# First hand-synchronised version of a fused cross-attention, layer-norm and top-2 mixture-of-experts kernel

A Trainium2 kernel in raw Bass, reviewed for correctness before it was run.

## The reference

~~~python
import numpy as np
import jax
import jax.numpy as jnp
def _softmax(x, axis=-1):
    return jax.nn.softmax(x, axis=axis)
def _gelu(x):
    return jax.nn.gelu(x, approximate=True)
def _silu(x):
    return jax.nn.silu(x)
def _sigmoid(x):
    return jax.nn.sigmoid(x)
def _layernorm(x, axis=-1, eps=1e-05):
    m = jnp.mean(x, axis=axis, keepdims=True)
    v = jnp.var(x, axis=axis, keepdims=True)
    return (x - m) / jnp.sqrt(v + eps)
def _scatter_add(tgt, idx, src, axis=0):
    return tgt.at[idx].add(src)
def _segment_sum(src, seg, n):
    return jax.ops.segment_sum(src, seg, n)
kernel_name = 'mk_xattn_ffn_d1_seqx_r8_33f476'
def setup_inputs(seed: int=0):
    np.random.seed(seed)
    _w = jnp.asarray
    def _rec_inputs():
        import jax
        import jax.numpy as jnp
        _rk = jax.random.key(seed)
        x = -0.0002928 + 1 * jax.random.normal(jax.random.fold_in(_rk, 1), (2, 256, 128), jnp.float32)
        _lenS = 256 - jax.random.randint(jax.random.fold_in(_rk, 7), (2,), 0, max(1, 256 // 4) + 1, jnp.int32)
        _lenS2 = 512 - jax.random.randint(jax.random.fold_in(_rk, 8), (2,), 0, max(1, 512 // 4) + 1, jnp.int32)
        _ctx_1024P = jax.random.normal(jax.random.fold_in(_rk, 11), (2, 16, 128), jnp.float32)
        _ctx_1024c = jax.random.dirichlet(jax.random.fold_in(_rk, 511), 0.3 * jnp.ones((16,), jnp.float32), (2, 512))
        _ctx_1024t = jnp.einsum('bsk,bkd->bsd', _ctx_1024c, _ctx_1024P)
        _ctx_1024t = _ctx_1024t * jax.lax.rsqrt(jnp.mean(jnp.square(_ctx_1024t)) + 1e-12) * 0.953939
        ctx_1024 = -1.39393e-06 + 0.999914 * (_ctx_1024t + 0.3 * jax.random.normal(jax.random.fold_in(_rk, 611), (2, 512, 128), jnp.float32))
        return (x, ctx_1024)
    x, ctx_1024 = _rec_inputs()
    def _L0_xattn_setup():
        import jax, jax.numpy as jnp
        import numpy as np
        B, S, D, DV = (1, 512, 128, 128)
        key = jax.random.key(seed)
        kq, kk, kv, ks, kp = jax.random.split(key, 5)
        return {'q': jax.random.normal(kq, (B, S, D), dtype=jnp.float32), 'k': jax.random.normal(kk, (B, S, D), dtype=jnp.float32), 'v': jax.random.normal(kv, (B, S, DV), dtype=jnp.float32), 'scale_factor': jax.random.normal(ks, (1,), dtype=jnp.float32), 'dropout_p': jax.random.uniform(kp, (1,), dtype=jnp.float32)}
    _L0_xattn_all = _L0_xattn_setup()
    _L0_xattn_in = {k: v for k, v in _L0_xattn_all.items() if k in ('scale_factor', 'dropout_p')}
    del _L0_xattn_all
    def _L0_ffn_setup():
        import jax, jax.numpy as jnp
        import numpy as np
        TOP_K = 2
        EPS = 1e-05
        def layer_norm(x, g, b):
            mu = jnp.mean(x, axis=-1, keepdims=True)
            var = jnp.mean(jnp.square(x - mu), axis=-1, keepdims=True)
            return (x - mu) * jax.lax.rsqrt(var + EPS) * g + b
        key = jax.random.key(seed)
        ks = jax.random.split(key, 12)
        B, S, D, F, E = (2, 256, 128, 512, 8)
        std = 0.02
        return {'x': jax.random.normal(ks[0], (B, S, D), jnp.float32), 'g1': jnp.ones((D,), jnp.float32), 'be1': jnp.zeros((D,), jnp.float32), 'mix_w': jax.random.normal(ks[1], (D, D), jnp.float32) * std, 'mix_b': jnp.zeros((D,), jnp.float32), 'g2': jnp.ones((D,), jnp.float32), 'be2': jnp.zeros((D,), jnp.float32), 'router_w': jax.random.normal(ks[2], (D, E), jnp.float32) * std, 'w1': jax.random.normal(ks[3], (E, D, F), jnp.float32) * std, 'b1': jnp.zeros((E, F), jnp.float32), 'w2': jax.random.normal(ks[4], (E, F, D), jnp.float32) * std, 'b2': jnp.zeros((E, D), jnp.float32)}
    _L0_ffn_all = _L0_ffn_setup()
    _L0_ffn_in = {k: v for k, v in _L0_ffn_all.items() if k in ('g1', 'be1', 'mix_w', 'mix_b', 'g2', 'be2', 'router_w', 'w1', 'b1', 'w2', 'b2')}
    del _L0_ffn_all
    return {'x': x, 'ctx_1024': ctx_1024, 'L0_xattn_scale_factor': _L0_xattn_in['scale_factor'], 'L0_xattn_dropout_p': _L0_xattn_in['dropout_p'], 'L0_ffn_g1': _L0_ffn_in['g1'], 'L0_ffn_be1': _L0_ffn_in['be1'], 'L0_ffn_mix_w': _L0_ffn_in['mix_w'], 'L0_ffn_mix_b': _L0_ffn_in['mix_b'], 'L0_ffn_g2': _L0_ffn_in['g2'], 'L0_ffn_be2': _L0_ffn_in['be2'], 'L0_ffn_router_w': _L0_ffn_in['router_w'], 'L0_ffn_w1': _L0_ffn_in['w1'], 'L0_ffn_b1': _L0_ffn_in['b1'], 'L0_ffn_w2': _L0_ffn_in['w2'], 'L0_ffn_b2': _L0_ffn_in['b2']}
def reference(x, ctx_1024, L0_xattn_scale_factor, L0_xattn_dropout_p, L0_ffn_g1, L0_ffn_be1, L0_ffn_mix_w, L0_ffn_mix_b, L0_ffn_g2, L0_ffn_be2, L0_ffn_router_w, L0_ffn_w1, L0_ffn_b1, L0_ffn_w2, L0_ffn_b2):
    import jax
    import jax.numpy as jnp
    def _L0_xattn_ref(q, k, v, scale_factor, dropout_p):
        import jax, jax.numpy as jnp
        import numpy as np
        B, S, D, DV = (1, 512, 128, 128)
        b, s, d = q.shape
        step = s // 4
        scale = q[:, ::step].reshape(b, -1)
        qk = jnp.einsum('bsd,btd->bst', q, k)
        scaled_qk = qk * scale[:, None, :]
        softmax_qk = jax.nn.softmax(scaled_qk, axis=-1)
        return jnp.einsum('bst,btv->bsv', softmax_qk, v)
    def _L0_ffn_ref(x, g1, be1, mix_w, mix_b, g2, be2, router_w, w1, b1, w2, b2):
        import jax, jax.numpy as jnp
        import numpy as np
        TOP_K = 2
        EPS = 1e-05
        def layer_norm(x, g, b):
            mu = jnp.mean(x, axis=-1, keepdims=True)
            var = jnp.mean(jnp.square(x - mu), axis=-1, keepdims=True)
            return (x - mu) * jax.lax.rsqrt(var + EPS) * g + b
        res = x
        n = layer_norm(x, g1, be1)
        x = res + n + (n @ mix_w + mix_b)
        res = x
        n = layer_norm(x, g2, be2)
        B, S, D = n.shape
        E = w1.shape[0]
        flat = n.reshape(-1, D)
        probs = jax.nn.softmax(flat @ router_w, axis=-1)
        topw, topi = jax.lax.top_k(probs, TOP_K)
        combine = jnp.sum(jax.nn.one_hot(topi, E, dtype=flat.dtype) * topw[..., None], axis=1)
        h = jax.nn.silu(jnp.einsum('td,edf->tef', flat, w1) + b1)
        y = jnp.einsum('tef,efd->ted', h, w2) + b2
        out = jnp.einsum('te,ted->td', combine, y)
        return res + out.reshape(B, S, D)
    x = x + _L0_xattn_ref(_layernorm(x, axis=-1), ctx_1024, ctx_1024, L0_xattn_scale_factor, L0_xattn_dropout_p)
    x = x + _L0_ffn_ref(_layernorm(x, axis=-1), L0_ffn_g1, L0_ffn_be1, L0_ffn_mix_w, L0_ffn_mix_b, L0_ffn_g2, L0_ffn_be2, L0_ffn_router_w, L0_ffn_w1, L0_ffn_b1, L0_ffn_w2, L0_ffn_b2)
    return x
_drawn_inputs = setup_inputs
def setup_inputs(seed=0):
    import zlib
    import numpy as np
    out = dict(_drawn_inputs(seed))
    spreads = {'L0_ffn_g1': (1.0, 0.2),
     'L0_ffn_be1': (0.0, 0.1),
     'L0_ffn_mix_b': (0.0, 0.269),
     'L0_ffn_g2': (1.0, 0.6),
     'L0_ffn_be2': (0.0, 0.8),
     'L0_ffn_b1': (0.0, 0.8),
     'L0_ffn_b2': (0.0, 0.8)}
    factors = {'L0_ffn_router_w': 8.0, 'L0_ffn_w1': 8.0, 'L0_ffn_w2': 8.0}
    for name, (base, spread) in spreads.items():
        noise = np.random.default_rng([zlib.crc32(name.encode()), seed]).standard_normal(out[name].shape)
        drawn = base * np.exp(spread * noise) if base else spread * noise
        out[name] = jnp.asarray(drawn.astype(out[name].dtype))
    for name, factor in factors.items():
        out[name] = (out[name] * factor).astype(out[name].dtype)
    return out
~~~

## The kernel

A first version; none has passed the check yet.

The kernel computes the whole layer in one launch with hand-placed semaphores: layer norm, cross-attention with scaled keys, a mixing projection, and an eight-expert top-2 feed-forward. The third layer norm of the reference is folded into the second by algebra, the residual `n` is folded into the mixing weight as `mixwi`, and reciprocal square roots are done on VectorE by a bit guess and Newton steps. Expert matmuls use float32r high and low parts in three products to keep near-fp32 accuracy. Eight PSUM banks rotate between phases, and the expert loop is a software pipeline over TensorE, ScalarE, VectorE and GpSimd.

~~~python
from contextlib import ExitStack
import concourse.bass as bass
from concourse import mybir
F32 = mybir.dt.float32
F32R = mybir.dt.float32r
I32 = mybir.dt.int32
ALU = mybir.AluOpType
ACT = mybir.ActivationFunctionType
AX_X = mybir.AxisListType.X
P = 128
EPS = 1e-5
TOP_K = 2
RSQRT_GUESS = float(0x5F3759DF)
NEWTON_STEPS = 3
def xattn_moe_kernel(nc: bass.Bass, x, ctx_kv, g1, be1, mix_w, mix_b, g2, be2, router_w, w1, b1, w2, b2, out):
    B, S, D = x.shape
    SK = ctx_kv.shape[1]
    E, _, F = w1.shape
    T = B * S // P
    TB = S // P
    KC = SK // P
    FC = F // P
    N = B * S
    STEP = S // 4
    assert D == P and KC == 4 and N == 512 and B == 2
    NCH = E * FC
    H_BANKS = 3
    H_BUFS = 4
    LAG = 3
    ROWS = NCH + 4
    x_tok = x.rearrange("b (n p) d -> p (b n) d", p=P)
    out_tok = out.rearrange("b (n p) d -> p (b n) d", p=P)
    kv_tok = ctx_kv.rearrange("b (n p) d -> b p n d", p=P)
    w1_view = w1.rearrange("e d f -> d e f")
    w2_view = w2.rearrange("e (c p) d -> p e c d", p=P)
    weight_rows = nc.dram_tensor("weight_rows", [E, N], F32, kind="Internal").ap()
    with ExitStack() as stack:
        def sb(name, shape, dt=F32):
            return stack.enter_context(nc.sbuf_tensor(name, shape, dt))
        def sem(name):
            return stack.enter_context(nc.semaphore(name))
        bank = [stack.enter_context(nc.psum_tensor(f"bank{i}", [P, 512], F32)) for i in range(8)]
        qT_ps, const_ps, kT_ps = [bank[0], bank[1]], bank[2], [bank[3], bank[4]]
        score_ps = [bank[5], bank[6], bank[7], bank[0]]
        pT_ps = [(bank[1], bank[2]), (bank[3], bank[4]), (bank[5], bank[6]), (bank[7], bank[0])]
        attn_ps = [bank[1], bank[3], bank[5], bank[7]]
        n1T_ps, mix_ps = [bank[2], bank[4]], [bank[6], bank[1], bank[3], bank[0]]
        n2T_ps, logit_ps = [bank[5], bank[7]], bank[2]
        hid_ps, y_ps = [bank[6], bank[1], bank[3]], [bank[0], bank[4]]
        rowsT_ps, b2_ps, outT_ps = bank[5], bank[7], [bank[2], bank[5]]
        ident = sb("ident", [P, P])
        xs = sb("xs", [P, T, D])
        kv = sb("kv", [P, B, KC, D])
        const_rows = sb("const_rows", [ROWS, P])
        const_cols = sb("const_cols", [P, ROWS])
        mixw = sb("mixw", [P, D])
        mixwi = sb("mixwi", [P, D])
        mixb = sb("mixb", [P, D])
        routw = sb("routw", [P, E])
        b2s = sb("b2s", [E, D])
        w1s = sb("w1s", [P, E, F])
        w2s = sb("w2s", [P, E, FC, D])
        w1h = sb("w1h", [P, E, F], F32R)
        w1l = sb("w1l", [P, E, F], F32R)
        w2h = sb("w2h", [P, E, FC, D], F32R)
        w2l = sb("w2l", [P, E, FC, D], F32R)
        stats = sb("stats", [P, T, 6])
        meanvar = sb("meanvar", [P, T, 2])
        var_eps = sb("var_eps", [P, 8])
        half_bits = sb("half_bits", [P, 8], I32)
        newton = sb("newton", [P, 8])
        rstd = sb("rstd", [P, 8])
        qn = sb("qn", [P, T, D])
        qT = sb("qT", [P, N])
        ks = sb("ks", [P, B, KC, D])
        kT = sb("kT", [P, B, SK])
        negmax = sb("negmax", [P, T])
        probs = sb("probs", [P, T, SK])
        probsum = sb("probsum", [P, T])
        probrec = sb("probrec", [P, T])
        pT = sb("pT", [P, T, SK])
        x1 = sb("x1", [P, T, D])
        z = sb("z", [P, T, D])
        zb = sb("zb", [P, T, D])
        u1 = sb("u1", [P, T, D])
        n1T = sb("n1T", [P, N])
        x2 = sb("x2", [P, T, D])
        u2 = sb("u2", [P, T, D])
        resid = sb("resid", [P, T, D])
        n2T = sb("n2T", [P, N])
        n2h = sb("n2h", [P, N], F32R)
        n2l = sb("n2l", [P, N], F32R)
        negtop = sb("negtop", [P, T])
        lshift = sb("lshift", [P, T, E])
        gate = sb("gate", [P, T, 2 * E])
        gate_rest = sb("gate_rest", [P, T, 2 * E])
        gate_sum = sb("gate_sum", [P, T])
        gate_rec = sb("gate_rec", [P, T])
        top8 = sb("top8", [P, T, 8])
        wanted = sb("wanted", [P, T, 8])
        picked = sb("picked", [P, T, E])
        weight = sb("weight", [P, T, E])
        weightT = sb("weightT", [E, N])
        weight_all = sb("weight_all", [P, E, N])
        hid = sb("hid", [P, H_BUFS, N])
        hidh = sb("hidh", [P, H_BUFS, N], F32R)
        hidl = sb("hidl", [P, H_BUFS, N], F32R)
        y_part = sb("y_part", [P, 2, N])
        acc = sb("acc", [P, N])
        result = sb("result", [P, T, D])
        warm = sb("warm", [P, 1])
        x_in, kv_in, out_done = sem("x_in"), [sem("kv_in0"), sem("kv_in1")], sem("out_done")
        rows_in, mixw_in, mixb_in, routw_in, b2_in = (sem(n) for n in ("rows_in", "mixw_in", "mixb_in", "routw_in", "b2_in"))
        w1_in = [sem(f"w1_in{e}") for e in range(E)]
        w2_in = [sem(f"w2_in{e}") for e in range(E)]
        zero_done, ident_ready, mixwi_ready, warm_set = (sem(n) for n in ("zero_done", "ident_ready", "mixwi_ready", "warm_set"))
        const_tp, const_ready = sem("const_tp"), sem("const_ready")
        dve_step = sem("dve_step")
        qn_ready, qT_tp, qT_ready, ks_ready, kT_tp, kT_ready = (sem(n) for n in ("qn_ready", "qT_tp", "qT_ready", "ks_ready", "kT_tp", "kT_ready"))
        score_ready, negmax_ready, prob_ready, pT_tp, pT_act, pT_dve, attn_ready, x1_ready = (
            sem(n) for n in ("score_ready", "negmax_ready", "prob_ready", "pT_tp", "pT_act", "pT_dve", "attn_ready", "x1_ready"))
        u1_ready, z_ready, zb_ready, u1_tp, n1T_ready, mix_ready, x2_ready = (
            sem(n) for n in ("u1_ready", "z_ready", "zb_ready", "u1_tp", "n1T_ready", "mix_ready", "x2_ready"))
        u2_ready, u2_tp, n2T_ready, n2h_ready, n2l_ready, resid_ready = (
            sem(n) for n in ("u2_ready", "u2_tp", "n2T_ready", "n2h_ready", "n2l_ready", "resid_ready"))
        logit_ready, lshift_ready, gate_ready, pads_ready, weight_ready, weightT_tp, weightT_ready = (
            sem(n) for n in ("logit_ready", "lshift_ready", "gate_ready", "pads_ready", "weight_ready", "weightT_tp", "weightT_ready"))
        rows_out, spread_in, b2_ready = sem("rows_out"), [sem(f"spread_in{e}") for e in range(E)], sem("b2_ready")
        w1h_ready, w2h_ready, w1l_ready, w2l_ready = (sem(n) for n in ("w1h_ready", "w2h_ready", "w1l_ready", "w2l_ready"))
        hid_mm, hid_ready, hidh_ready, hidl_ready, hid_used, y_part_ready, acc_ready = (
            sem(n) for n in ("hid_mm", "hid_ready", "hidh_ready", "hidl_ready", "hid_used", "y_part_ready", "acc_ready"))
        acc_tp, result_ready = sem("acc_tp"), sem("result_ready")
        block = stack.enter_context(nc.Block())
        @block.sync
        def _(sp):
            sp.dma_start(xs[:], x_tok).then_inc(x_in, 16)
            sp.dma_start(kv[:, 0], kv_tok[0]).then_inc(kv_in[0], 16)
            sp.dma_start(kv[:, 1], kv_tok[1]).then_inc(kv_in[1], 16)
            sp.dma_start(const_rows[0:NCH, :], b1.rearrange("e (c p) -> (e c) p", p=P)).then_inc(rows_in, 16)
            for i, v in enumerate((g1, be1, g2, be2)):
                sp.dma_start(const_rows[NCH + i:NCH + i + 1, :], v.rearrange("(o d) -> o d", o=1)).then_inc(rows_in, 16)
            sp.dma_start(mixw[:], mix_w).then_inc(mixw_in, 16)
            sp.dma_start(mixb[:], mix_b.partition_broadcast(P)).then_inc(mixb_in, 16)
            sp.dma_start(routw[:], router_w).then_inc(routw_in, 16)
            sp.dma_start(b2s[:], b2).then_inc(b2_in, 16)
            for e in range(E):
                sp.dma_start(w1s[:, e], w1_view[:, e]).then_inc(w1_in[e], 16)
                sp.dma_start(w2s[:, e], w2_view[:, e]).then_inc(w2_in[e], 16)
            sp.wait_ge(weightT_ready, 1)
            sp.dma_start(weight_rows, weightT[:]).then_inc(rows_out, 16)
            sp.wait_ge(rows_out, 16)
            for e in range(E):
                sp.dma_start(weight_all[:, e, :], weight_rows[e, :].partition_broadcast(P)).then_inc(spread_in[e], 16)
            for half in range(2):
                sp.wait_ge(result_ready, half + 1)
                sp.dma_start(out_tok[:, 2 * half:2 * half + 2], result[:, 2 * half:2 * half + 2]).then_inc(out_done, 16)
            sp.wait_ge(out_done, 32)
        @block.gpsimd
        def _(pool):
            nc.gpsimd.memset(ident[:], 0.0).then_inc(zero_done, 1)
            pool.wait_ge(zero_done, 1)
            nc.gpsimd.affine_select(out=ident[:], in_=ident[:], compare_op=ALU.not_equal, fill=1.0, base=0,
                                    pattern=[[-1, P]], channel_multiplier=1).then_inc(ident_ready, 1)
            pool.wait_ge(ident_ready, 1)
            pool.wait_ge(mixw_in, 16)
            nc.gpsimd.tensor_tensor(mixwi[:], mixw[:], ident[:], ALU.add).then_inc(mixwi_ready, 1)
            def low_parts(e):
                pool.wait_ge(w1h_ready, e + 1)
                nc.gpsimd.tensor_tensor(w1l[:, e], w1s[:, e], w1h[:, e].bitcast(F32), ALU.subtract).then_inc(w1l_ready, 1)
                pool.wait_ge(w2h_ready, e + 1)
                nc.gpsimd.tensor_tensor(w2l[:, e], w2s[:, e], w2h[:, e].bitcast(F32), ALU.subtract).then_inc(w2l_ready, 1)
            low_parts(0)
            pool.wait_ge(mixb_in, 16)
            for i in range(T):
                pool.wait_ge(z_ready, i + 1)
                nc.gpsimd.tensor_tensor(zb[:, i], z[:, i], mixb[:], ALU.add).then_inc(zb_ready, 1)
            low_parts(1)
            for i in range(T):
                pool.wait_ge(x2_ready, i + 1)
                nc.gpsimd.tensor_tensor(resid[:, i], x1[:, i], x2[:, i], ALU.add).then_inc(resid_ready, 1)
            for e in range(E):
                if e + 2 < E:
                    low_parts(e + 2)
                if 0 < e < E - 1:
                    pool.wait_ge(y_part_ready, e + 1)
                    pool.wait_ge(acc_ready, e)
                    nc.gpsimd.tensor_tensor(acc[:], acc[:], y_part[:, e % 2], ALU.add).then_inc(acc_ready, 1)
        @block.scalar
        def _(act):
            act.wait_ge(warm_set, 1)
            nc.scalar.activation(warm[:], warm[:], ACT.Exp)
            for b in range(B):
                act.wait_ge(qT_tp, b + 1)
                nc.scalar.copy(qT[:, b * S:(b + 1) * S], qT_ps[b][:, 0:S]).then_inc(qT_ready, 1)
            act.wait_ge(const_tp, 1)
            nc.scalar.copy(const_cols[:], const_ps[:, 0:ROWS]).then_inc(const_ready, 1)
            for b in range(B):
                act.wait_ge(kT_tp, b + 1)
                nc.scalar.copy(kT[:, b], kT_ps[b][:]).then_inc(kT_ready, 1)
            def half_pT(i):
                act.wait_ge(pT_tp, i + 1)
                nc.scalar.copy(pT[:, i, 0:256], pT_ps[i][0][:, 0:256]).then_inc(pT_act, 1)
            for i in range(T):
                act.wait_ge(negmax_ready, i + 1)
                nc.scalar.activation(probs[:, i], score_ps[i][:], ACT.Exp, bias=negmax[:, i:i + 1],
                                     accum_out=probsum[:, i:i + 1]).then_inc(prob_ready, 1)
                if i:
                    half_pT(i - 1)
            half_pT(T - 1)
            for b in range(B):
                act.wait_ge(u1_tp, b + 1)
                if b == 0:
                    act.wait_ge(const_ready, 1)
                cols = slice(b * S, (b + 1) * S)
                nc.scalar.activation(n1T[:, cols], n1T_ps[b][:, 0:S], ACT.Identity, bias=const_cols[:, NCH + 1:NCH + 2],
                                     scale=const_cols[:, NCH:NCH + 1]).then_inc(n1T_ready, 1)
            for b in range(B):
                act.wait_ge(u2_tp, b + 1)
                cols = slice(b * S, (b + 1) * S)
                nc.scalar.activation(n2T[:, cols], n2T_ps[b][:, 0:S], ACT.Identity, bias=const_cols[:, NCH + 3:NCH + 4],
                                     scale=const_cols[:, NCH + 2:NCH + 3]).then_inc(n2T_ready, 1)
            act.wait_ge(lshift_ready, 1)
            act.wait_ge(pads_ready, 1)
            nc.scalar.activation(gate[:, :, 0:E], lshift[:], ACT.Exp).then_inc(gate_ready, 1)
            def silu(n):
                act.wait_ge(hid_mm, n + 1)
                if n >= H_BUFS:
                    act.wait_ge(hidl_ready, n - H_BUFS + 1)
                nc.scalar.activation(hid[:, n % H_BUFS], hid_ps[n % H_BANKS][:], ACT.Silu,
                                     bias=const_cols[:, n:n + 1]).then_inc(hid_ready, 1)
            def high_part(n):
                act.wait_ge(hid_ready, n + 1)
                if n >= H_BUFS:
                    act.wait_ge(hid_used, n - H_BUFS + 1)
                nc.scalar.copy(hidh[:, n % H_BUFS], hid[:, n % H_BUFS]).then_inc(hidh_ready, 1)
            for n in range(NCH):
                silu(n)
                if n:
                    high_part(n - 1)
            high_part(NCH - 1)
        @block.vector
        def _(dve):
            steps = [0]
            def then(ins):
                steps[0] += 1
                ins.then_inc(dve_step, 1)
                dve.wait_ge(dve_step, steps[0])
            def row_stats(src, i):
                nc.vector.bn_stats(stats[:, i], src[:, i]).then_inc(dve_step, 1)
                steps[0] += 1
            def aggregate(tiles):
                dve.wait_ge(dve_step, steps[0])
                for i in tiles:
                    nc.vector.bn_aggr(meanvar[:, i], stats[:, i]).then_inc(dve_step, 1)
                    steps[0] += 1
                dve.wait_ge(dve_step, steps[0])
            def rsqrt(n):
                v, y, t = var_eps[:, 0:n], rstd[:, 0:n], newton[:, 0:n]
                then(nc.vector.tensor_scalar(half_bits[:, 0:n], v.bitcast(I32), 1, None, ALU.logical_shift_right))
                then(nc.vector.tensor_scalar(y.bitcast(I32), half_bits[:, 0:n], -1.0, RSQRT_GUESS, ALU.mult, ALU.add))
                for _ in range(NEWTON_STEPS):
                    then(nc.vector.tensor_tensor(t, y, y, ALU.mult))
                    then(nc.vector.scalar_tensor_tensor(out=t, in0=t, scalar=-0.5, in1=v, op0=ALU.mult, op1=ALU.mult))
                    then(nc.vector.scalar_tensor_tensor(out=y, in0=t, scalar=1.5, in1=y, op0=ALU.add, op1=ALU.mult))
            def normalized(dst, src, i, col):
                return nc.vector.tensor_scalar(dst[:, i], src[:, i], meanvar[:, i, 0:1], rstd[:, col:col + 1],
                                               ALU.subtract, ALU.mult)
            def weight_high(e):
                dve.wait_ge(w1_in[e], 16)
                nc.vector.tensor_copy(w1h[:, e], w1s[:, e]).then_inc(w1h_ready, 1)
                dve.wait_ge(w2_in[e], 16)
                nc.vector.tensor_copy(w2h[:, e], w2s[:, e]).then_inc(w2h_ready, 1)
            nc.vector.memset(warm[:], 0.0).then_inc(warm_set, 1)
            nc.vector.memset(gate[:], -1.0).then_inc(pads_ready, 1)
            then(nc.vector.memset(wanted[:], -1.0))
            dve.wait_ge(x_in, 16)
            for i in range(T):
                row_stats(xs, i)
            aggregate(range(T))
            then(nc.vector.tensor_scalar(var_eps[:, 0:T], meanvar[:, :, 1], EPS, None, ALU.add))
            rsqrt(T)
            for i in range(T):
                normalized(qn, xs, i, i).then_inc(qn_ready, 1)
            for b in range(B):
                dve.wait_ge(qT_ready, b + 1)
                dve.wait_ge(kv_in[b], 16)
                for j in range(KC):
                    col = b * S + STEP * j
                    nc.vector.tensor_scalar(ks[:, b, j], kv[:, b, j], qT[:, col:col + 1], None,
                                            ALU.mult).then_inc(ks_ready, 1)
            weight_high(0)
            def row_max(i):
                dve.wait_ge(score_ready, i + 1)
                nc.vector.reduce_max(negmax[:, i:i + 1], score_ps[i][:], AX_X, negate=True).then_inc(negmax_ready, 1)
            def half_pT(i):
                dve.wait_ge(pT_tp, i + 1)
                nc.vector.tensor_copy(pT[:, i, 256:512], pT_ps[i][1][:, 0:256]).then_inc(pT_dve, 1)
            def attended(i):
                dve.wait_ge(prob_ready, i + 1)
                then(nc.vector.reciprocal(probrec[:, i:i + 1], probsum[:, i:i + 1]))
                dve.wait_ge(attn_ready, i + 1)
                nc.vector.scalar_tensor_tensor(out=x1[:, i], in0=attn_ps[i][:, 0:D], scalar=probrec[:, i:i + 1],
                                               in1=xs[:, i], op0=ALU.mult, op1=ALU.add).then_inc(x1_ready, 1)
                dve.wait_ge(x1_ready, i + 1)
                row_stats(x1, i)
            def norm1(b):
                tiles = range(b * TB, (b + 1) * TB)
                aggregate(tiles)
                var = meanvar[:, b * TB:(b + 1) * TB, 1]
                nc.vector.tensor_scalar(var_eps[:, 0:TB], var, 1.0 + EPS, EPS * EPS, ALU.mult, ALU.add).then_inc(dve_step, 1)
                steps[0] += 1
                then(nc.vector.tensor_scalar(var_eps[:, TB:2 * TB], var, EPS, None, ALU.add))
                rsqrt(2 * TB)
                for k, i in enumerate(tiles):
                    normalized(u1, x1, i, k).then_inc(u1_ready, 1)
                for k, i in enumerate(tiles):
                    normalized(z, x1, i, TB + k).then_inc(z_ready, 1)
            def norm2(b):
                tiles = range(b * TB, (b + 1) * TB)
                for i in tiles:
                    dve.wait_ge(mix_ready, i + 1)
                    dve.wait_ge(zb_ready, i + 1)
                    nc.vector.tensor_tensor(x2[:, i], mix_ps[i][:, 0:D], zb[:, i], ALU.add).then_inc(x2_ready, 1)
                for i in tiles:
                    dve.wait_ge(x2_ready, i + 1)
                    row_stats(x2, i)
                aggregate(tiles)
                then(nc.vector.tensor_scalar(var_eps[:, 0:TB], meanvar[:, b * TB:(b + 1) * TB, 1], EPS, None, ALU.add))
                dve.wait_ge(z_ready, (b + 1) * TB)
                rsqrt(TB)
                for k, i in enumerate(tiles):
                    normalized(u2, x2, i, k).then_inc(u2_ready, 1)
            def split_n2(b):
                cols = slice(b * S, (b + 1) * S)
                dve.wait_ge(n2T_ready, b + 1)
                nc.vector.tensor_copy(n2h[:, cols], n2T[:, cols]).then_inc(n2h_ready, 1)
                dve.wait_ge(n2h_ready, b + 1)
                nc.vector.tensor_tensor(n2l[:, cols], n2T[:, cols], n2h[:, cols].bitcast(F32),
                                        ALU.subtract).then_inc(n2l_ready, 1)
            row_max(0)
            row_max(1)
            half_pT(0)
            row_max(2)
            half_pT(1)
            row_max(3)
            weight_high(1)
            attended(0)
            attended(1)
            half_pT(2)
            norm1(0)
            half_pT(3)
            attended(2)
            attended(3)
            norm1(1)
            norm2(0)
            split_n2(0)
            norm2(1)
            split_n2(1)
            dve.wait_ge(logit_ready, T)
            logits = logit_ps[:, 0:T * E].rearrange("p (t e) -> p t e", e=E)
            then(nc.vector.reduce_max(negtop[:], logits, AX_X, negate=True))
            nc.vector.tensor_tensor(lshift[:], logits, negtop[:].unsqueeze(2).broadcast_to([P, T, E]),
                                    ALU.add).then_inc(lshift_ready, 1)
            weight_high(2)
            dve.wait_ge(gate_ready, 1)
            then(nc.vector.reduce_sum(gate_sum[:], gate[:, :, 0:E], AX_X))
            then(nc.vector.reciprocal(gate_rec[:], gate_sum[:]))
            for i in range(T):
                then(nc.vector.max(top8[:, i], gate[:, i, 0:E]))
            then(nc.vector.tensor_copy(wanted[:, :, 0:TOP_K], top8[:, :, 0:TOP_K]))
            for i in range(T):
                then(nc.vector.match_replace(gate_rest[:, i], wanted[:, i], gate[:, i], 0.0))
            then(nc.vector.tensor_tensor(picked[:], gate[:, :, 0:E], gate_rest[:, :, 0:E], ALU.subtract))
            nc.vector.tensor_tensor(weight[:], picked[:], gate_rec[:].unsqueeze(2).broadcast_to([P, T, E]),
                                    ALU.mult).then_inc(weight_ready, 1)
            dve.wait_ge(weightT_tp, 1)
            nc.vector.tensor_copy(weightT[:], rowsT_ps[0:E, :]).then_inc(weightT_ready, 1)
            def low_part(n):
                dve.wait_ge(hidh_ready, n + 1)
                if n >= H_BUFS:
                    dve.wait_ge(hid_used, n - H_BUFS + 1)
                nc.vector.tensor_tensor(hidl[:, n % H_BUFS], hid[:, n % H_BUFS], hidh[:, n % H_BUFS].bitcast(F32),
                                        ALU.subtract).then_inc(hidl_ready, 1)
            def weigh(e):
                dve.wait_ge(hid_used, (e + 1) * FC)
                dve.wait_ge(spread_in[e], 16)
                if e >= 3:
                    dve.wait_ge(acc_ready, e - 1)
                nc.vector.tensor_tensor(y_part[:, e % 2], y_ps[e % 2][:], weight_all[:, e], ALU.mult).then_inc(y_part_ready, 1)
                if e == 0:
                    dve.wait_ge(y_part_ready, 1)
                    dve.wait_ge(b2_ready, 1)
                    nc.vector.tensor_tensor(acc[:], b2_ps[:], y_part[:, 0], ALU.add).then_inc(acc_ready, 1)
                if e == E - 1:
                    dve.wait_ge(y_part_ready, E)
                    dve.wait_ge(acc_ready, E - 1)
                    nc.vector.tensor_tensor(acc[:], acc[:], y_part[:, e % 2], ALU.add).then_inc(acc_ready, 1)
            for n in range(NCH):
                low_part(n)
                if n % FC == 1 and n // FC + 3 < E:
                    weight_high(n // FC + 3)
                if n >= FC + LAG and (n - FC - LAG) % FC == 0:
                    weigh((n - FC - LAG) // FC)
            weigh(E - 1)
            dve.wait_ge(resid_ready, T)
            for half in range(2):
                dve.wait_ge(acc_tp, half + 1)
                nc.vector.tensor_tensor(result[:, 2 * half:2 * half + 2].rearrange("p t d -> p (t d)"), outT_ps[half][:, 0:S],
                                        resid[:, 2 * half:2 * half + 2].rearrange("p t d -> p (t d)"),
                                        ALU.add).then_inc(result_ready, 1)
        @block.tensor
        def _(pe):
            pe.wait_ge(ident_ready, 1)
            pe.wait_ge(rows_in, 80)
            nc.tensor.transpose(const_ps[:, 0:ROWS], const_rows[:], ident[0:ROWS, 0:ROWS]).then_inc(const_tp, 1)
            for i in range(T):
                pe.wait_ge(qn_ready, i + 1)
                last = nc.tensor.transpose(qT_ps[i // TB][:, i % TB * P:(i % TB + 1) * P], qn[:, i], ident[:])
                if i % TB == TB - 1:
                    last.then_inc(qT_tp, 1)
            for b in range(B):
                for j in range(KC):
                    pe.wait_ge(ks_ready, b * KC + j + 1)
                    last = nc.tensor.transpose(kT_ps[b][:, j * P:(j + 1) * P], ks[:, b, j], ident[:])
                last.then_inc(kT_tp, 1)
            def scores(i):
                pe.wait_ge(qT_ready, i // TB + 1)
                pe.wait_ge(kT_ready, i // TB + 1)
                nc.tensor.matmul(score_ps[i][:], qT[:, i * P:(i + 1) * P], kT[:, i // TB], start=True,
                                 stop=True).then_inc(score_ready, 1)
            def turn_probs(i):
                pe.wait_ge(prob_ready, i + 1)
                if i == 0:
                    pe.wait_ge(qT_ready, B)
                    pe.wait_ge(const_ready, 1)
                if i == 1:
                    pe.wait_ge(kT_ready, B)
                for j in range(KC):
                    last = nc.tensor.transpose(pT_ps[i][j // 2][:, j % 2 * P:(j % 2 + 1) * P], probs[:, i, j * P:(j + 1) * P], ident[:])
                last.then_inc(pT_tp, 1)
            def attend(i):
                pe.wait_ge(pT_act, i + 1)
                pe.wait_ge(pT_dve, i + 1)
                for j in range(KC):
                    last = nc.tensor.matmul(attn_ps[i][:, 0:D], pT[:, i, j * P:(j + 1) * P], kv[:, i // TB, j],
                                            start=(j == 0), stop=(j == KC - 1))
                last.then_inc(attn_ready, 1)
            def mix(b):
                for i in range(b * TB, (b + 1) * TB):
                    pe.wait_ge(u1_ready, i + 1)
                    last = nc.tensor.transpose(n1T_ps[b][:, i % TB * P:(i % TB + 1) * P], u1[:, i], ident[:])
                last.then_inc(u1_tp, 1)
                pe.wait_ge(n1T_ready, b + 1)
                if b == 0:
                    pe.wait_ge(mixwi_ready, 1)
                for i in range(b * TB, (b + 1) * TB):
                    nc.tensor.matmul(mix_ps[i][:, 0:D], n1T[:, i * P:(i + 1) * P], mixwi[:], start=True,
                                     stop=True).then_inc(mix_ready, 1)
            def route(b):
                for i in range(b * TB, (b + 1) * TB):
                    pe.wait_ge(u2_ready, i + 1)
                    last = nc.tensor.transpose(n2T_ps[b][:, i % TB * P:(i % TB + 1) * P], u2[:, i], ident[:])
                last.then_inc(u2_tp, 1)
                pe.wait_ge(n2T_ready, b + 1)
                if b == 0:
                    pe.wait_ge(routw_in, 16)
                for i in range(b * TB, (b + 1) * TB):
                    nc.tensor.matmul(logit_ps[:, i * E:(i + 1) * E], n2T[:, i * P:(i + 1) * P], routw[:], start=True,
                                     stop=True).then_inc(logit_ready, 1)
            for i in range(T):
                scores(i)
                if i >= 2:
                    turn_probs(i - 2)
            turn_probs(2)
            attend(0)
            turn_probs(3)
            attend(1)
            attend(2)
            attend(3)
            mix(0)
            mix(1)
            route(0)
            route(1)
            def hidden(n):
                e, w = n // FC, slice((n % FC) * P, (n % FC + 1) * P)
                if n == 0:
                    pe.wait_ge(n2h_ready, B)
                    pe.wait_ge(n2l_ready, B)
                if n >= H_BANKS:
                    pe.wait_ge(hid_ready, n - H_BANKS + 1)
                if n % FC == 0:
                    pe.wait_ge(w1h_ready, e + 1)
                    pe.wait_ge(w1l_ready, e + 1)
                ps = hid_ps[n % H_BANKS][:]
                nc.tensor.matmul(ps, w1h[:, e, w], n2h[:], start=True, stop=False)
                nc.tensor.matmul(ps, w1h[:, e, w], n2l[:], start=False, stop=False)
                nc.tensor.matmul(ps, w1l[:, e, w], n2h[:], start=False, stop=True).then_inc(hid_mm, 1)
            def project(n):
                e, c, buf = n // FC, n % FC, n % H_BUFS
                if c == 0:
                    pe.wait_ge(w2h_ready, e + 1)
                    pe.wait_ge(w2l_ready, e + 1)
                    if e >= 2:
                        pe.wait_ge(y_part_ready, e - 1)
                pe.wait_ge(hidh_ready, n + 1)
                ps = y_ps[e % 2][:]
                nc.tensor.matmul(ps, w2h[:, e, c], hidh[:, buf], start=(c == 0), stop=False)
                nc.tensor.matmul(ps, w2l[:, e, c], hidh[:, buf], start=False, stop=False)
                pe.wait_ge(hidl_ready, n + 1)
                nc.tensor.matmul(ps, w2h[:, e, c], hidl[:, buf], start=False, stop=(c == FC - 1)).then_inc(hid_used, 1)
            def turn_weights():
                pe.wait_ge(weight_ready, 1)
                for i in range(T):
                    last = nc.tensor.transpose(rowsT_ps[0:E, i * P:(i + 1) * P], weight[:, i], ident[:])
                last.then_inc(weightT_tp, 1)
            def weighted_b2():
                pe.wait_ge(weightT_ready, 1)
                pe.wait_ge(b2_in, 16)
                nc.tensor.matmul(b2_ps[:], b2s[:], weightT[:], start=True, stop=True).then_inc(b2_ready, 1)
            for n in range(NCH + LAG):
                if n < NCH:
                    hidden(n)
                if n == 2:
                    turn_weights()
                if n >= LAG:
                    project(n - LAG)
                if n == LAG:
                    weighted_b2()
            pe.wait_ge(acc_ready, E)
            for i in range(T):
                last = nc.tensor.transpose(outT_ps[i // TB][:, i % TB * P:(i % TB + 1) * P], acc[:, i * P:(i + 1) * P], ident[:])
                if i % 2:
                    last.then_inc(acc_tp, 1)
_INS = ['x', 'ctx_1024', 'L0_ffn_g1', 'L0_ffn_be1', 'L0_ffn_mix_w', 'L0_ffn_mix_b', 'L0_ffn_g2', 'L0_ffn_be2',
        'L0_ffn_router_w', 'L0_ffn_w1', 'L0_ffn_b1', 'L0_ffn_w2', 'L0_ffn_b2']
_OUT = ((2, 256, 128), 'float32')
def kernel(**inputs):
    import numpy as _np
    import concourse.bacc as _bacc
    from concourse import mybir as _mybir
    from concourse.bass_utils import run_bass_kernel_spmd as _run
    nc = _bacc.Bacc("TRN2", target_bir_lowering=False, num_devices=1)
    arrays, args = {}, []
    for name in _INS:
        a = _np.ascontiguousarray(inputs[name])
        arrays[f"in_{name}_dram"] = a
        args.append(nc.dram_tensor(f"in_{name}_dram", a.shape, _mybir.dt.from_np(a.dtype), kind="ExternalInput").ap())
    args.append(nc.dram_tensor("out_dram", _OUT[0], _mybir.dt.from_np(_np.dtype(_OUT[1])), kind="ExternalOutput").ap())
    xattn_moe_kernel(nc, *args)
    r = _run(nc, [arrays], core_ids=[0])
    return r.results[0]["out_dram"]
~~~

## The check

The check is the build for the chip, then a run in the instruction-level simulator with its race detector on. The run must end, and the outputs must be finite and agree with the reference within bounds. The ways it can end:

A. it passes
B. a data race: two accesses to the same memory (SBUF, PSUM or DRAM) that nothing orders, a PSUM bank conflict among them
C. a semaphore race: a wait that different increments can meet, or an increment or clear that is not ordered with a wait and can change what the wait sees
D. deadlock or hang: instructions wait on each other for ever, whether the build finds the cycle, the simulator stops, or the run times out
E. NaN or inf turns up in an output or on the way
F. wrong values: finite, but they differ from the reference by more than the check allows
G. a read of memory that was never written or still holds another tile's data, or an access out of bounds
H. the build refuses the kernel: no space, an operand or instruction that the hardware rules do not allow, or a check of the builder such as low-precision accumulation
I. the chip stops the program with an error

## The review, before the run

**SBUF space.** The six 16 KiB weight arrays, `weight_all`, three 8 KiB hidden rings and the rest sum to about 211,600 bytes per partition. The Trainium skill's SBUF page gives 224 KiB less a 16 KiB descriptor scratch, so about 208 KiB usable. It fits by about 1.2 KiB; padding small tensors to 32 bytes costs about 140 bytes. The margin is thin but positive. There are 89 semaphores.

**PSUM banks.** Each handover was traced.
- Bank 0: `qT_ps[0]`, `score_ps[3]` (after `qT_ready` 2), `pT_ps[3][1]` (after `prob_ready` 4), `mix_ps[3]` (after `pT_dve` 4), `y_ps[0]` (after `n2h_ready` 2).
- Banks 1 and 2: `turn_probs(0)` waits `qT_ready` 2 and `const_ready`.
- Banks 3 and 4: `turn_probs(1)` waits `kT_ready` 2.
- Banks 5, 6 and 7: `turn_probs(2)` and `turn_probs(3)` wait until the matching Exp has read the scores.
- ScalarE and VectorE split each pT copy across two banks, so their reads do not collide.
- The four logit matmuls share bank 2, each with start and stop, so clearing written bits harms nothing.
- `y_ps` reuse: expert e waits `y_part_ready` e-1, which is the read of expert e-2.

**Hidden ring.** `silu(n)` waits `hidl_ready` n-3, so `low_part(n-4)` has read `hid`. `high_part(n)` and `low_part(n)` wait `hid_used` n-3, so `project(n-4)` has finished. `hidden(n)` waits `hid_ready` n-2 over three banks. All are exact.

**Accumulator.** `acc_ready` gets 1 from VectorE, 2 to 7 from GpSimd and 8 from VectorE. Each increment follows a wait for the previous one, so no wait can be met by a different increment. `weigh(3)` waits for 2, when `y_part[1]` has been read. `weigh(2)` has no explicit wait for VectorE's own read of `y_part[0]`; in-order completion plus `hidl_ready` to `hid_used` covers it.

**Deadlock.** `low_part(7)` precedes `weigh(0)` and needs `high_part(7)`, which follows `silu(8)`. That needs `hidden(8)` and `w1l_ready` 3, which GpSimd supplies before its first accumulate. In general `low_parts(e+2)` sits behind the add for e-1, which needs `hidden(4e+4)` and so only `low_parts(e+1)`. `project(4e)` runs at iteration 4e+3, after the `hidden(4e)` that `weigh(e-2)` depends on. No cycle was found. In the attention phase `attend(1)` needs `prob_ready` 4 through `turn_probs(3)`; `row_max(3)` comes before `attended(0)`, so it clears.

**Same-engine hazards.** VectorE read-after-write chains go through `then`, `aggregate` or self-waits on `x1_ready`, `x2_ready`, `n2h_ready` and `y_part_ready`. `rstd` is rewritten in `norm1(1)` after `norm1(0)` read it; the waits in `attended(2)` and `attended(3)` sit between. This is sound if a later VectorE completion implies earlier ones.

**DMA.** `rows_in` is waited at 80, the total of five transfers. `weight_rows` is read back only after `rows_out` 16, and each spread has its own semaphore.

**Uninitialised reads.** All 36 rows of `const_rows` are loaded. The `gate` pads are set to -1 before ScalarE fills the first eight columns. The six spare -1 entries in `wanted` match pads only.

**Algebra and numerics.** Normalising z again gives (x-m)/sqrt(var(1+eps)+eps²), which is the first `var_eps` column pair. Scale index t = 128j+d maps to `qT` column `b*S + STEP * j`. The final sum x1+x2+experts is `resid` plus the transposed `acc`. Max subtraction bounds both softmaxes. The integer guess loses low bits in fp32, but three Newton steps repair it. Router logits use full fp32, so a top-2 flip is unlikely.

**Least trusted.** The SBUF total comes first, then builder acceptance of float32r outputs and calls such as `reduce_max(..., negate=True)`, then the WAR pairs that lean on in-order VectorE completion.

Chances: A 64%, B 9%, C 3%, D 3%, E 2%, F 5%, G 2%, H 11%, I 1%.

Forecast: A

## The result

The version passed the check.

## Why

The run shows only that the version passes. No earlier try and no run with a part left out is shown, so every reason below comes from the code, and every slip named is not run.

**Deadlock around the gate weights.** VectorE has `dve.wait_ge(weightT_tp, 1)` in its code before the loop that calls `low_part(0)`. TensorE reaches `if n == 2: turn_weights()` before trip 3, where `project(0)` first runs and waits `hidl_ready` for `low_part(0)`. TensorE therefore gives `weightT_tp` before it needs anything from `low_part`. Had `turn_weights()` come after `project(0)`, TensorE would wait for `low_part(0)` while VectorE, still ahead of it, waited for the transposes. That would be a hang.

**Hidden ring.** `high_part` and `low_part` hold `wait_ge(hid_used, n - H_BUFS + 1)`. For n = 4 this asks for 1, which is `project(0)`, the last reader of slot 0. Dropping the `+ 1` would ask for 0, and the wait would then name no reader of slot 0. The order would still hold by another path: `silu(5)`, ahead of `high_part(4)`, waits for `hidden(5)`, which TensorE runs after `project(0)`, and `low_part(4)` waits for `high_part(4)`.

**`y_part` and `acc`.** `weigh(3)` rewrites `y_part[:, 1]`, which GpSimd reads for e = 1 and answers with the second `acc_ready`. The line `dve.wait_ge(acc_ready, e - 1)` asks for 2. With `e - 2` it would ask for 1, the increment VectorE itself makes in `weigh(0)`. For e = 3 the order would still hold, because `hid_used` 16 comes after `hidden(16)`, whose `w1l_ready` 5 GpSimd gives after that add. For e = 7 no later `hidden` stands in, and the write could overtake GpSimd's read for e = 5. Each increment of `acc_ready` follows a wait for the one before it, so the count names one event.

**Accumulation groups.** A `y_ps` group stays open over four `project` calls while `hidden` opens and closes groups between them. This is safe because `y_ps` is banks 0 and 4, `hid_ps` is 6, 1 and 3, `rowsT_ps` is 5 and `b2_ps` is 7. Moving `b2_ps` to bank 0 would let `weighted_b2`, issued right after `project(0)`, overwrite the open sum.

**Bank readers.** ScalarE's Exp waits `negmax_ready`, so it reads a score bank only after VectorE's `reduce_max`. The two halves of each probability transpose lie in different banks, so ScalarE and VectorE can copy at once.

**DMA counts.** Five transfers share `rows_in`, and the wait is for 80, the full sum. The Trainium skill's page "DMA: Bandwidth & Descriptors" says partial counts from transfers in flight can mix. A wait for 16 would not name the `b1` transfer. The read-back of `weight_rows` waits for `rows_out` at 16.

**Numbers.** The twice-normalised row has denominator sqrt(var(1+eps)+eps²), which is `1.0 + EPS, EPS * EPS`. The expert products keep high×high, high×low and low×high. The router uses unsplit fp32 operands, which protects the choice of two experts.

**Space.** The tensors add up to 211,604 bytes per partition before padding. The build took them.

**Not settled.** Some VectorE rewrites have no wait that names the earlier read. An example is `weigh(2)` writing `y_part[:, 0]` after the add in `weigh(0)`. The pass does not show whether the detector orders these by engine order or through the chain of `hidl_ready` and `hid_used`. The size of the numeric margin is not shown either.

## On a chip

A chip run is not shown. The Trainium skill's page "VectorE: DVE Perf Modes" warns that queue order alone does not make a same-engine read-after-write safe. The read-after-write chains here do carry waits, but the rewrites that lean on VectorE order, and the accuracy of the chip's float32r products and of its Exp and Silu tables against the bounds, are left open.

## The review in hindsight

The forecast of A was right. The steps that decided it were the bank-by-bank handover list and the ring counts, such as "`high_part(n)` and `low_part(n)` wait `hid_used` n-3", which match the code exactly. The doubts put first, the SBUF total and the builder's view of float32r outputs and `negate=True`, were closed by the pass.

Two places were left thin. The deadlock paragraph treats the weight prefetch and the attention phase but never the loop-entry cycle between `turn_weights()` and `project(0)`, where VectorE waits `weightT_tp` ahead of all of its `low_part` calls. Placing the two waits in code order shows it is safe because trip 2 comes before trip 3. The PSUM paragraph follows bank 0 through to `y_ps` but lists few of the later handovers of the other banks, and it does not say that the open `y_ps` groups interleave with the `start=True` matmuls of `hidden` and `weighted_b2`. The bank lists show that no bank is shared.

## What to carry to other kernels

In a hand-synchronised pipeline, put in a small trip number for each ring and check that the wait names the last reader of the slot, whichever engine that is. List the banks of every accumulation group that stays open while other groups start, and check that they are disjoint. Where one engine does one-off work ahead of its loop, check that its partner serves that work before the partner's first wait on the loop. Where several DMAs share a semaphore, wait for the full sum.
